# A change to a kernel

A Trainium2 kernel in Tile for eight cores. Each change is traced through the code before it is run; then its result is given, and at the end why.

## The inputs

From the reference program:

~~~python
kernel_name = 'mk_adaln_d1_jaxref_r4_e2a5cf'
~~~

The reference program's inputs, by name, type and shape, before any split over the cores:

~~~text
L0_attn_hidden_states: bfloat16 [4, 1024, 256]
L0_attn_Wq: bfloat16 [1024, 256]
L0_attn_Wk: bfloat16 [1024, 256]
L0_attn_Wv: bfloat16 [1024, 256]
L0_attn_Wa: bfloat16 [16, 256]
L0_attn_ba: bfloat16 [16]
L0_attn_Wb: bfloat16 [16, 256]
L0_attn_bb: bfloat16 [16]
L0_attn_conv_q_w: bfloat16 [1024, 1, 4]
L0_attn_conv_q_b: bfloat16 [1024]
L0_attn_conv_k_w: bfloat16 [1024, 1, 4]
L0_attn_conv_k_b: bfloat16 [1024]
L0_attn_conv_v_w: bfloat16 [1024, 1, 4]
L0_attn_conv_v_b: bfloat16 [1024]
L0_attn_Wg: bfloat16 [1024, 256]
L0_attn_bg: bfloat16 [1024]
L0_attn_Wo: bfloat16 [256, 1024]
L0_ffn_router_w: bfloat16 [8, 256]
L0_ffn_w1: bfloat16 [8, 512, 256]
L0_ffn_b1: bfloat16 [8, 512]
L0_ffn_w2: bfloat16 [8, 256, 512]
L0_ffn_b2: bfloat16 [8, 256]
L0_c: bfloat16 [4, 256]
L0_wmod: bfloat16 [256, 1536]
~~~

## The kernel

This version passes the check below.

~~~python
from concourse import mybir
import concourse.bass as bass
from concourse.replica_groups import get_hbm_peer
BF = mybir.dt.bfloat16
F32 = mybir.dt.float32
I32 = mybir.dt.int32
U16 = mybir.dt.uint16
ACT = mybir.ActivationFunctionType
ALU = mybir.AluOpType
AX = mybir.AxisListType
def input_shard_spec():
    ab = ("core_a", "core_b")
    return {
        "L0_attn_hidden_states": (ab, None, None),
        "L0_attn_Wq": ("hbm", None),
        "L0_attn_Wk": ("hbm", None),
        "L0_attn_Wv": ("hbm", None),
        "L0_attn_Wg": ("hbm", None),
        "L0_attn_Wa": ("hbm", None),
        "L0_attn_Wb": ("hbm", None),
        "L0_attn_ba": ("hbm",),
        "L0_attn_bb": ("hbm",),
        "L0_attn_conv_q_w": ("hbm", None, None),
        "L0_attn_conv_k_w": ("hbm", None, None),
        "L0_attn_conv_v_w": ("hbm", None, None),
        "L0_attn_conv_q_b": ("hbm",),
        "L0_attn_conv_k_b": ("hbm",),
        "L0_attn_conv_v_b": ("hbm",),
        "L0_attn_bg": ("hbm",),
        "L0_attn_Wo": (None, "hbm"),
        "L0_c": (ab, None),
    }
CLIP = 5.0
THR = 5.0
def kernel(tc, ins, outs):
    nc = tc.nc
    V, S, G, T = nc.vector, nc.scalar, nc.gpsimd, nc.tensor
    pid = nc.partition_id()
    x_in = ins["L0_attn_hidden_states"]
    NC_, NP, CH = 16, 4, 64
    U = NC_ * NP
    import contextlib
    es = contextlib.ExitStack()
    cst = es.enter_context(tc.sbuf_pool(name="cst", bufs=1))
    big = es.enter_context(tc.sbuf_pool(name="big", bufs=1))
    wk = es.enter_context(tc.sbuf_pool(name="wk", bufs=2))
    ps = es.enter_context(tc.psum_pool(name="ps", bufs=1))
    def psum(shape, dt=F32, tag="pt"):
        t = ps.tile([128, 512], F32, name=tag, tag=tag, bufs={"pt": 5, "pi": 3}[tag])
        n = 1
        for s in shape[1:]:
            n *= s
        v = t[:] if dt == F32 else t[:].bitcast(dt)
        v = v[:, 0:n]
        if len(shape) == 3:
            v = v.rearrange("p (a b) -> p a b", a=shape[1])
        elif len(shape) == 4:
            v = v.rearrange("p (a b c) -> p a b c", a=shape[1], b=shape[2])
        return v
    def q3(n):
        return ins[f"L0_attn_{n}"].rearrange("(a p) -> a p", p=128)
    crow = cst.tile([2, 128], BF, name="crow")
    nc.scalar.dma_start(out=crow[:], in_=ins["L0_c"][0].rearrange("(a p) -> a p", p=128))
    xt = big.tile([128, 8, 256], BF, name="xt", tag="xt")
    nc.sync.dma_start(out=xt[:, 0:4], in_=x_in[0, 0:512].rearrange("(a p) d -> p a d", p=128))
    wmod = big.tile([128, 2, 1536], BF, name="wmod", tag="sA")
    wmv = ins["L0_wmod"].rearrange("(a p) n -> p a n", p=128)
    nc.sync.dma_start(out=wmod[:, :, 0:512], in_=wmv[:, :, 0:512])
    WT_ = {}
    def load_w(n):
        WT_[n] = big.tile([128, 2, 512], BF, name=f"W{n}T", tag=f"W{n}T")
        nc.sync.dma_start_transpose(out=WT_[n][:], in_=ins[f"L0_attn_W{n}"][:, :])
    load_w("k")
    wab = cst.tile([16, 256], BF, name="wab")
    nc.scalar.dma_start(out=wab[0:8, :], in_=ins["L0_attn_Wa"][:, :])
    nc.scalar.dma_start(out=wab[8:16, :], in_=ins["L0_attn_Wb"][:, :])
    nc.sync.dma_start(out=xt[:, 4:8], in_=x_in[0, 512:1024].rearrange("(a p) d -> p a d", p=128))
    cw = {}
    for n in "kqv":
        cw[n] = cst.tile([128, 4, 4], BF, name=f"cw{n}")
    def load_cw(n):
        nc.sync.dma_start(out=cw[n][:], in_=ins[f"L0_attn_conv_{n}_w"].rearrange("(a p) o k -> p a (o k)", p=128))
    load_cw("k")
    brow = cst.tile([16, 128], BF, name="brow")
    for i, n in ((1, "conv_k_b"), (0, "conv_q_b"), (2, "conv_v_b"), (3, "bg")):
        nc.sync.dma_start(out=brow[4 * i:4 * i + 4, :], in_=q3(n))
    abb = cst.tile([1, 16], BF, name="abb")
    nc.sync.dma_start(out=abb[:, 0:8], in_=ins["L0_attn_ba"].rearrange("(o a) -> o a", o=1))
    nc.sync.dma_start(out=abb[:, 8:16], in_=ins["L0_attn_bb"].rearrange("(o a) -> o a", o=1))
    load_w("q")
    load_cw("q")
    load_w("v")
    load_cw("v")
    nc.sync.dma_start(out=wmod[:, :, 512:1536], in_=wmv[:, :, 512:1536])
    load_w("g")
    rwn = cst.tile([8, 256], BF, name="rwn")
    nc.sync.dma_start(out=rwn[:], in_=ins["L0_ffn_router_w"][:, :])
    b1n = cst.tile([32, 128], BF, name="b1n")
    nc.sync.dma_start(out=b1n[:], in_=ins["L0_ffn_b1"].rearrange("e (a p) -> (e a) p", p=128))
    b2n = cst.tile([8, 256], BF, name="b2n")
    nc.sync.dma_start(out=b2n[:], in_=ins["L0_ffn_b2"][:, :])
    hfi = pid % 2
    xo = []
    for h in range(2):
        xo.append(big.tile([128, 2, 256], BF, name=f"xo{h}"))
        nc.sync.dma_start(out=xo[h][:], in_=x_in[0, bass.ds(hfi * 256 + h * 512, 256), :].rearrange("(a p) d -> p a d", p=128))
    WoT = big.tile([128, 4, 256], BF, name="WoT")
    nc.sync.dma_start_transpose(out=WoT[:], in_=ins["L0_attn_Wo"][:, :])
    w1T = big.tile([128, 8, 2, 512], BF, name="w1T")
    w2a = big.tile([128, 4, 4, 256], BF, name="w2a")
    for e in range(8):
        nc.sync.dma_start_transpose(out=w1T[:, e], in_=ins["L0_ffn_w1"][e])
        if e < 4:
            nc.sync.dma_start_transpose(out=w2a[:, e], in_=ins["L0_ffn_w2"][e])
    w2T = [w2a, None]
    ident = cst.tile([128, 128], BF, name="ident")
    V.memset(ident[:], 0.0)
    G.affine_select(out=ident[:], in_=ident[:], compare_op=ALU.not_equal, fill=1.0, base=0,
                    pattern=[[-1, 128]], channel_multiplier=1)
    identf = cst.tile([128, 128], F32, name="identf")
    V.tensor_copy(identf[:], ident[:])
    id2 = cst.tile([128, 64], BF, name="id2")
    V.tensor_tensor(id2[:], ident[:, 0:64], ident[:, 64:128], op=ALU.add)
    ones = cst.tile([128, 64], BF, name="ones")
    V.memset(ones[:], 1.0)
    zer = cst.tile([128, 64], F32, name="zer")
    V.memset(zer[:], 0.0)
    epsc = cst.tile([128, 1], F32, name="epsc")
    V.memset(epsc[:], 1e-5)
    stmp = cst.tile([128, 32], BF, name="stmp")
    G.memset(stmp[:], 1.0)
    G.affine_select(out=stmp[:], in_=stmp[:], compare_op=ALU.is_ge, fill=0.0, base=0,
                    pattern=[[-4, 32]], channel_multiplier=1)
    G.affine_select(out=stmp[:], in_=stmp[:], compare_op=ALU.is_ge, fill=0.0, base=3,
                    pattern=[[4, 32]], channel_multiplier=-1)
    selc = cst.tile([128, 16], BF, name="selc")
    G.tensor_tensor(selc[:], stmp[:, 0:16], stmp[:, 16:32], op=ALU.add)
    dm = cst.tile([128, 4], F32, name="dm")
    V.tensor_reduce(dm[:], identf[:].rearrange("p (k a) -> p a k", a=4), axis=AX.X, op=ALU.add)
    e63 = cst.tile([128, 2, 64], F32, name="e63")
    V.tensor_copy(e63[:, 0], identf[:, 63:64].to_broadcast([128, 64]))
    V.tensor_copy(e63[:, 1], identf[:, 127:128].to_broadcast([128, 64]))
    def transp(dst, src, rows, cols):
        p = psum([128, rows], BF)
        T.transpose(p[0:cols, 0:rows], src, ident[0:rows, 0:rows])
        V.tensor_copy(dst, p[0:cols, 0:rows])
    cT = cst.tile([128, 2], BF, name="cT")
    csil = cst.tile([2, 128], BF, name="csil")
    S.activation(csil[:], crow[:], ACT.Silu)
    p = psum([128, 2], BF)
    T.transpose(p[:, 0:2], csil[:], ident[0:2, 0:2])
    S.copy(cT[:], p[:, 0:2])
    modc = cst.tile([128, 8], F32, name="modc")
    def mod_cols(i0, whichs):
        mp = psum([128, 4])
        for w_i, which in enumerate(whichs):
            for dt_ in range(2):
                col = which * 256 + dt_ * 128
                for kt in range(2):
                    T.matmul(mp[:, w_i * 2 + dt_:w_i * 2 + dt_ + 1], wmod[:, kt, col:col + 128], cT[:, kt:kt + 1],
                             start=(kt == 0), stop=(kt == 1))
        V.tensor_copy(modc[:, i0:i0 + 4], mp)
        V.tensor_scalar(modc[:, i0 + 2:i0 + 4], modc[:, i0 + 2:i0 + 4], 1.0, None, ALU.add)
    mod_cols(0, [0, 1])
    def layernorm_g(src, nt, dstT, off, sh_i, sc_i):
        mv = wk.tile([128, 8, 2], F32, name="mv")
        for t in range(nt):
            b6 = wk.tile([128, 6], F32, name="b6")
            V.bn_stats(b6[:], src[:, t])
            V.bn_aggr(mv[:, t], b6[:])
        rs = wk.tile([128, 8], F32, name="rs")
        S.activation(rs[:, 0:nt], mv[:, 0:nt, 1], ACT.Sqrt, bias=epsc[:])
        V.reciprocal(rs[:, 0:nt], rs[:, 0:nt])
        h0s = []
        for t in range(nt):
            h0 = wk.tile([128, 256], BF, name="h0", bufs=4)
            V.tensor_scalar(h0[:], src[:, t], mv[:, t, 0:1], rs[:, t:t + 1], ALU.subtract, ALU.mult)
            h0s.append(h0)
        yield
        for t in range(nt):
            h0 = h0s[t]
            p = psum([128, 2, 128], BF)
            for kt in range(2):
                T.transpose(p[:, kt], h0[:, kt * 128:(kt + 1) * 128], ident[:])
            for kt in range(2):
                dst = dstT[:, kt, off + t * 128:off + (t + 1) * 128]
                if kt == 0:
                    S.activation(dst, p[:, kt], ACT.Identity,
                                 bias=modc[:, sh_i + kt:sh_i + kt + 1], scale=modc[:, sc_i + kt:sc_i + kt + 1])
                else:
                    V.tensor_scalar(dst, p[:, kt], modc[:, sc_i + kt:sc_i + kt + 1], modc[:, sh_i + kt:sh_i + kt + 1],
                                    ALU.mult, ALU.add)
    def layernorm_T(*a):
        for _ in layernorm_g(*a):
            pass
    hT = big.tile([128, 2, 1024], BF, name="hT", tag="hT")
    layernorm_T(xt[:, 0:4], 4, hT, 0, 0, 2)
    bcol = cst.tile([128, 16], F32, name="bcol")
    transp(bcol[:], brow[:], 16, 128)
    wabT = cst.tile([128, 2, 2, 2, 4], BF, name="wabT")
    for kt in range(2):
        p = psum([128, 16], BF)
        T.transpose(p[:, 0:16], wab[:, kt * 128:(kt + 1) * 128], ident[0:16, 0:16])
        V.tensor_copy(wabT[:, kt].rearrange("p r a q -> p a q r"), p[:, 0:16].rearrange("p (a q r) -> p a q r", a=2, r=2))
    abbp = cst.tile([1, 2, 2, 4], BF, name="abbp")
    V.tensor_copy(abbp[:].rearrange("p r a q -> p a q r"), abb[:].rearrange("p (a q r) -> p a q r", a=2, r=2))
    KQ = [big.tile([128, 4, 2, 512], BF, name=f"KQ_{h}", tag=f"KQ{h}") for h in range(2)]
    vT = [big.tile([128, 4, 512], BF, name=f"vT_{h}", tag=f"vT{h}") for h in range(2)]
    gT = big.tile([128, 4, 1024], BF, name="gT")
    uT = {}
    for n, tg in (("k", "NG1"), ("q", "BP1"), ("v", "MQ1")):
        uT[n] = big.tile([128, 4, 1028], BF, name=f"u{n}", tag=tg)
        V.memset(uT[n][:, :, 0:3], 0.0)
    dst_of = {"k": lambda ct, hf: KQ[hf][:, ct, 0], "q": lambda ct, hf: KQ[hf][:, ct, 1], "v": lambda ct, hf: vT[hf][:, ct]}
    bi_of = {"q": 0, "k": 1, "v": 2}
    nev = [0]
    def proj_u(n, ct, hf):
        p = psum([128, 512])
        for kt in range(2):
            T.matmul(p, WT_[n][:, kt, ct * 128:(ct + 1) * 128], hT[:, kt, hf * 512:(hf + 1) * 512],
                     start=(kt == 0), stop=(kt == 1))
        d = uT[n][:, ct, 3 + hf * 512:3 + (hf + 1) * 512]
        if hf == 1 or (n == "k" and ct % 2 == 1):
            S.copy(d, p)
        else:
            V.tensor_copy(d, p)
    def make_dg(n):
        dgs = []
        dga = big.tile([128, 4, 4, 128], BF, name=f"dg{n}", tag={"k": "X", "v": "UW", "q": "Y"}[n])
        for ct in range(4):
            dg = dga[:, ct]
            G.tensor_tensor(dg, ident[:].unsqueeze(1).to_broadcast([128, 4, 128]),
                            cw[n][:, ct].unsqueeze(2).to_broadcast([128, 4, 128]), op=ALU.mult)
            dgs.append(dg)
        return dgs
    def conv(n, dgs, ct, hf):
        p = psum([128, 512])
        for j in range(4):
            T.matmul(p, dgs[ct][:, j], uT[n][:, ct, hf * 512 + j:hf * 512 + j + 512], start=(j == 0), stop=(j == 3))
        bi = bi_of[n]
        S.activation(dst_of[n](ct, hf), p, ACT.Silu, bias=bcol[:, bi * 4 + ct:bi * 4 + ct + 1])
    def project(n, hfs, dgs):
        tiles = [(ct, hf) for hf in hfs for ct in range(4)]
        proj_u(n, *tiles[0])
        for i in range(len(tiles)):
            if i + 1 < len(tiles):
                proj_u(n, *tiles[i + 1])
            conv(n, dgs, *tiles[i])
            yield
    def run(g, n=None):
        for i, _ in enumerate(g):
            if n is not None and i + 1 >= n:
                return
    def weave(main, fill, per):
        acc = 0.0
        for _ in main:
            acc += per
            while acc >= 1.0:
                acc -= 1.0
                next(fill, None)
    def chain(*gs):
        for g in gs:
            yield from g
    def project_g(hf):
        for ct in range(4):
            p = psum([128, 512])
            for kt in range(2):
                T.matmul(p, WT_["g"][:, kt, ct * 128:(ct + 1) * 128], hT[:, kt, hf * 512:(hf + 1) * 512],
                         start=(kt == 0), stop=(kt == 1))
            S.activation(gT[:, ct, hf * 512:(hf + 1) * 512], p, ACT.Silu, bias=bcol[:, 12 + ct:13 + ct])
            yield
    dgk = make_dg("k")
    run(project("k", [0], dgk))
    dgq = make_dg("q")
    pq0 = project("q", [0], dgq)
    run(pq0, 1)
    layernorm_T(xt[:, 4:8], 4, hT, 512, 0, 2)
    run(pq0, 1)
    zp = psum([128, 16, 8])
    for r in range(2):
        for c in range(16):
            for kt in range(2):
                T.matmul(zp[r * 64:(r + 1) * 64, c], hT[:, kt, c * 64:(c + 1) * 64], wabT[:, kt, r].rearrange("p a q -> p (a q)"),
                         start=(kt == 0), stop=(kt == 1))
    zb = psum([128, 8])
    for r in range(2):
        T.matmul(zb[r * 64:(r + 1) * 64], ones[0:1, 0:64], abbp[:, r].rearrange("p a q -> p (a q)"), start=True, stop=True)
    zbs = cst.tile([128, 8], F32, name="zbs")
    V.tensor_copy(zbs[:], zb)
    zs = cst.tile([128, 16, 8], F32, name="zs")
    V.tensor_tensor(zs[:], zp, zbs[:].unsqueeze(1).to_broadcast([128, 16, 8]), op=ALU.add)
    ab = cst.tile([128, 16, 2, 4], F32, name="ab")
    S.activation(ab[:], zs[:].rearrange("p c (a q) -> p c a q", a=2), ACT.Sigmoid)
    al2 = cst.tile([128, 2, 16, 4], F32, name="al2")
    aT = cst.tile([128, 2, 64], F32, name="aT")
    aH = cst.tile([128, 2, 64], BF, name="aH")
    Yx = cst.tile([128, 2, 4, 64], BF, name="Yx")
    GT = cst.tile([64, 2, 64], F32, name="GT")
    YG = cst.tile([64, 2, 4, 64], BF, name="YG")
    Gam = cst.tile([128, 64], F32, name="Gam")
    gamh = cst.tile([128, 64], BF, name="gamh")
    gcb = cst.tile([128, 64], F32, name="gcb")
    def alpha_chain():
        V.tensor_copy(al2[:], ab[:, :, 0].unsqueeze(1).to_broadcast([128, 2, 16, 4]))
        yield
        p = psum([128, 128])
        T.transpose(p, al2[:].rearrange("p a c q -> p (a c q)"), identf[:])
        V.tensor_copy(aT[:].rearrange("p a b -> p (a b)"), p)
        V.tensor_copy(aH[:], aT[:])
        V.tensor_tensor(aH[64:128], aT[64:128], aH[64:128], op=ALU.subtract)
        V.memset(aH[:, :, 0:1], 0.0)
        for r in range(2):
            V.tensor_tensor_scan(GT[:, r], aT[0:64, r], zer[0:64], 1.0, ALU.mult, ALU.add)
        yield
        p = psum([128, 64])
        T.transpose(p, GT[:].rearrange("p a b -> p (a b)"), identf[0:64, 0:64])
        V.tensor_copy(Gam[:], p)
        V.tensor_copy(gamh[:], Gam[:])
        yield
        p = psum([128, 64])
        T.matmul(p, e63[:].rearrange("p a b -> p (a b)"), Gam[:], start=True, stop=True)
        V.tensor_copy(gcb[:], p)
        for r in range(2):
            V.tensor_tensor(Yx[:, r], aH[:, r].unsqueeze(1).to_broadcast([128, 4, 64]),
                            dm[:].unsqueeze(2).to_broadcast([128, 4, 64]), op=ALU.mult)
            V.tensor_tensor(YG[:, r], GT[:, r].unsqueeze(1).to_broadcast([64, 4, 64]),
                            dm[0:64].unsqueeze(2).to_broadcast([64, 4, 64]), op=ALU.mult)
        yield
    nrm = cst.tile([128, 64], F32, name="nrm")
    rw = cst.tile([128, 64], F32, name="rw")
    def norms(h):
        n2 = psum([128, 64])
        for ct in range(4):
            ksq = wk.tile([128, 512], BF, name="ksq", tag="kr")
            kk = KQ[h][:, ct, 0]
            G.tensor_tensor(ksq[:], kk, kk, op=ALU.mult)
            for c in range(8):
                for r in range(2):
                    T.matmul(n2[r * 64:(r + 1) * 64, c * 4 + ct:c * 4 + ct + 1],
                             ksq[r * 64:(r + 1) * 64, c * 64:(c + 1) * 64], ones[r * 64:(r + 1) * 64, 0:1],
                             start=True, stop=True)
            yield
        us = slice(h * 32, (h + 1) * 32)
        S.activation(nrm[:, us], n2[:, 0:32], ACT.Sqrt)
        V.tensor_scalar(nrm[:, us], nrm[:, us], 1e-12, None, ALU.max)
        V.reciprocal(rw[:, us], nrm[:, us])
        V.scalar_tensor_tensor(rw[:, us], rw[:, us], -1.0, rw[:, us], ALU.mult, ALU.mult)
        V.tensor_scalar(nrm[:, us], nrm[:, us], -1.0, None, ALU.mult)
        rv = rw[:, us].rearrange("p (c q) -> p c q", q=4)
        V.tensor_tensor(rv, rv, ab[:, h * 8:(h + 1) * 8, 1], op=ALU.mult)
    zm = {}
    LV = [2, 4, 8, 16, 32]
    mtmp = cst.tile([128, 64], BF, name="mtmp")
    for m in LV:
        mtmp = wk.tile([128, 64], BF, name="mtmp")
        G.memset(mtmp[:], 1.0)
        nb = 64 // m
        v = mtmp[:].rearrange("p (b c) -> p b c", c=m)
        G.affine_select(out=v, in_=v, compare_op=ALU.is_ge, fill=0.0, base=-m,
                        pattern=[[-2 * m, nb], [0, m]], channel_multiplier=1)
        G.affine_select(out=v, in_=v, compare_op=ALU.is_ge, fill=0.0, base=2 * m - 1,
                        pattern=[[2 * m, nb], [0, m]], channel_multiplier=-1)
        z = cst.tile([128, 32], BF, name=f"zm{m}")
        G.tensor_tensor(z[:], mtmp[:, 0:32], mtmp[:, 32:64], op=ALU.add)
        zm[m] = z
    ym = cst.tile([128, 64], BF, name="ym")
    ymt = wk.tile([128, 2, 32, 2], BF, name="ymt")
    G.memset(ymt[:], 0.0)
    yv = ymt[:].rearrange("p a b e -> p (a b) e")
    G.affine_select(out=yv[:, :, 1], in_=yv[:, :, 1], compare_op=ALU.not_equal, fill=1.0, base=0,
                    pattern=[[-2, 64]], channel_multiplier=1)
    G.tensor_tensor(ym[:].rearrange("p (b e) -> p b e", e=2), ymt[:, 0], ymt[:, 1], op=ALU.add)
    BP, NG, MQ, Dh, AB = ([None, None] for _ in range(5))
    kap = cst.tile([128, 64], F32, name="kap")
    kqd = [nc.dram_tensor(f"kqd{h}", [128, 4, 2, 512], BF) for h in range(2)]
    def gram(h):
        BP[h] = big.tile([128, 32, 3, 64], BF, name=f"BP_{h}", tag=f"BP{h}")
        NG[h] = big.tile([128, 32, 2, 64], BF, name=f"NG_{h}", tag=f"NG{h}")
        MQ[h] = big.tile([128, 32, 2, 64], BF, name=f"MQ_{h}", tag=f"MQ{h}")
        Dh[h] = big.tile([128, 32, 64], BF, name=f"D_{h}", tag=("xt", "vT0")[h])
        AB[h] = big.tile([128, 32, 2, 64], BF, name=f"AB_{h}", tag=("AB0", "KQ0")[h])
        nc.sync.dma_start(out=kqd[h][:, :, :, :], in_=KQ[h][:])
        for cc in range(4):
            c2 = h * 4 + cc
            ul = slice(cc * 8, cc * 8 + 8)
            ug = slice(c2 * 8, c2 * 8 + 8)
            p = psum([128, 2, 256])
            pg = psum([128, 2, 256])
            for k in range(2):
                c = 2 * c2 + k
                for r in range(2):
                    T.matmul(p[r * 64:(r + 1) * 64, k], selc[:, c:c + 1].to_broadcast([128, 64]), Yx[:, r].rearrange("p a b -> p (a b)"),
                             start=True, stop=True)
                    T.matmul(pg[r * 64:(r + 1) * 64, k], selc[0:64, c:c + 1].to_broadcast([64, 64]), YG[:, r].rearrange("p a b -> p (a b)"),
                             start=True, stop=True)
            dw = wk.tile([128, 8, 64], BF, name="dw")
            G.tensor_tensor(dw[:], id2[:].unsqueeze(1).to_broadcast([128, 8, 64]),
                            rw[:, ug].unsqueeze(2).to_broadcast([128, 8, 64]), op=ALU.mult)
            G.tensor_tensor(MQ[h][:, ul, 1], id2[:].unsqueeze(1).to_broadcast([128, 8, 64]),
                            gcb[:, ug].unsqueeze(2).to_broadcast([128, 8, 64]), op=ALU.mult)
            D = Dh[h][:, ul]
            V.tensor_tensor_scan(D.rearrange("p a b -> p (a b)"), p.rearrange("p a b -> p (a b)"),
                                 dw[:].rearrange("p a b -> p (a b)"), 0.0, ALU.mult, ALU.add)
            for k in range(2):
                c = 2 * c2 + k
                cx = slice((cc * 2 + k) * 64, (cc * 2 + k + 1) * 64)
                g = psum([128, 4, 2, 64])
                for q in range(4):
                    for r in range(2):
                        R = slice(r * 64, (r + 1) * 64)
                        T.matmul(g[R, q], KQ[h][R, q, 0, cx], KQ[h][R, q, :, cx],
                                 start=True, stop=True)
                V.tensor_tensor(BP[h][:, cc * 8 + k * 4:cc * 8 + k * 4 + 4, 0:2], g,
                                D[:, k * 4:(k + 1) * 4].unsqueeze(2).to_broadcast([128, 4, 2, 64]), op=ALU.mult)
            for k in range(2):
                c = 2 * c2 + k
                V.tensor_tensor(MQ[h][:, cc * 8 + k * 4:cc * 8 + k * 4 + 4, 0], KQ[h][:, :, 1, (cc * 2 + k) * 64:(cc * 2 + k + 1) * 64],
                                pg[:, k].rearrange("p (q t) -> p q t", q=4), op=ALU.mult)
            pk = psum([128, 8, 64], BF)
            pv = psum([128, 8, 64], BF)
            for k in range(2):
                cx = slice((cc * 2 + k) * 64, (cc * 2 + k + 1) * 64)
                for q in range(4):
                    for r in range(2):
                        R = slice(r * 64, (r + 1) * 64)
                        T.transpose(pk[R, k * 4 + q], KQ[h][R, q, 0, cx], ident[R, R])
                        T.transpose(pv[R, k * 4 + q], vT[h][R, q, cx], ident[R, R])
            kr = wk.tile([128, 8, 64], BF, name="kr")
            S.copy(kr[:], pk)
            S.activation(AB[h][:, ul, 1], pk, ACT.Abs)
            V.tensor_reduce(kap[:, ug], AB[h][:, ul, 1], axis=AX.X, op=ALU.max)
            V.tensor_tensor(BP[h][:, ul, 2], pk, D[:, :, 63:64].to_broadcast([128, 8, 64]), op=ALU.mult)
            G.tensor_tensor(NG[h][:, ul, 1], kr[:], gamh[:, ug].unsqueeze(2).to_broadcast([128, 8, 64]), op=ALU.mult)
            V.tensor_tensor(NG[h][:, ul, 0], pv, nrm[:, ug].unsqueeze(2).to_broadcast([128, 8, 64]), op=ALU.mult)
            yield
    ZB = {}
    Ys_ = [None, None]
    def halves(t, hh, m):
        return t.rearrange("p u (b h c) -> p u b h c", h=2, c=m)[:, :, :, hh]
    def inverse(h):
        X = big.tile([128, 32, 64], BF, name="X", tag="X")
        Y = big.tile([128, 32, 64], BF, name="Y", tag="Y")
        for gi in range(4):
            us = slice(gi * 8, gi * 8 + 8)
            G.tensor_tensor(Y[:, us], BP[h][:, us, 0], ym[:].unsqueeze(1).to_broadcast([128, 8, 64]), op=ALU.mult)
            V.tensor_tensor(Y[:, us], Y[:, us], id2[:].unsqueeze(1).to_broadcast([128, 8, 64]), op=ALU.add)
        for gi in range(2):
            p = psum([128, 16, 64], BF, tag="pi")
            for u in range(16):
                for r in range(2):
                    R = slice(r * 64, (r + 1) * 64)
                    T.transpose(p[R, u], Y[R, gi * 16 + u], ident[R, R])
            S.copy(X[:, gi * 16:gi * 16 + 16], p)
        def zstep(m, gi):
            us = slice(gi * 16, (gi + 1) * 16)
            Xf = halves(X[:, us], 0, m)
            ZB[m, gi] = big.tile([128, 16, 64], BF, name="ZB", tag="ZB", bufs=4)
            G.tensor_copy(ZB[m, gi][:], id2[:].unsqueeze(1).to_broadcast([128, 16, 64]))
            z = psum([128, 16, 32], tag="pi")
            for u in range(16):
                for r in range(2):
                    R = slice(r * 64, (r + 1) * 64)
                    T.matmul(z[R, u].rearrange("p (b c) -> p b c", c=m), BP[h][R, gi * 16 + u, 0], Xf[R, u],
                             start=True, stop=True)
            Zf = halves(ZB[m, gi][:], 0, m)
            if m == 32:
                V.copy_predicated(Zf[:, :, 0], zm[m][:].bitcast(U16).unsqueeze(1).to_broadcast([128, 16, 32]), z)
            else:
                V.copy_predicated(Zf, zm[m][:].bitcast(U16).rearrange("p (b c) -> p b c", c=m).unsqueeze(1).to_broadcast([128, 16, 32 // m, m]),
                                  z.rearrange("p u (b c) -> p u b c", c=m))
        def upd(m, gi):
            us = slice(gi * 16, (gi + 1) * 16)
            Xf, Ys, Zf = halves(X[:, us], 0, m), halves(Y[:, us], 1, m), halves(ZB[m, gi][:], 0, m)
            px = None
            if m < 32:
                px = psum([128, 16, 32], tag="pi")
                pm = px.rearrange("p u (b c) -> p u b c", c=m)
                for u in range(16):
                    for r in range(2):
                        R = slice(r * 64, (r + 1) * 64)
                        T.matmul(pm[R, u], Y[R, gi * 16 + u], Zf[R, u], start=True, stop=True)
                S.copy(Xf, pm)
            py = psum([128, 16, 32], tag="pi")
            pm = py.rearrange("p u (b c) -> p u b c", c=m)
            for u in range(16):
                for r in range(2):
                    R = slice(r * 64, (r + 1) * 64)
                    T.matmul(pm[R, u], ZB[m, gi][R, u], Ys[R, u], start=True, stop=True)
            S.copy(Ys, pm)
        Ys_[h] = Y
        yield
        zstep(2, 0)
        yield
        for m in LV:
            zstep(m, 1)
            yield
            upd(m, 0)
            yield
            if m < 32:
                zstep(m * 2, 0)
                yield
            upd(m, 1)
            yield
    Sst_ = [None]
    yg = [None, None]
    UWs = [None, None]
    WTs = [None, None]
    def mats(h, Y):
        WTs[h] = big.tile([128, 32, 64], BF, name="WTt", tag=("hT", "X")[h])
        UW = big.tile([128, 32, 2, 64], BF, name="UW", tag="UW")
        UWs[h] = UW
        for gi in range(8):
            p = psum([128, 4, 2, 64])
            for u in range(4):
                for r in range(2):
                    R = slice(r * 64, (r + 1) * 64)
                    T.matmul(p[R, u], Y[R, gi * 4 + u], NG[h][R, gi * 4 + u], start=True, stop=True)
            S.copy(UW[:, gi * 4:gi * 4 + 4], p)
        for gi in range(8):
            p = psum([128, 4, 2, 64])
            for u in range(4):
                for r in range(2):
                    R = slice(r * 64, (r + 1) * 64)
                    T.matmul(p[R, u], UW[R, gi * 4 + u, 1], BP[h][R, gi * 4 + u, 1:3], start=True, stop=True)
            mq = MQ[h][:, gi * 4:gi * 4 + 4]
            V.tensor_tensor(mq, mq, p, op=ALU.add)
    def mats_b(h, Y):
        for gi in range(4):
            p = psum([128, 8, 64])
            for u in range(8):
                for r in range(2):
                    R = slice(r * 64, (r + 1) * 64)
                    T.matmul(p[R, u], NG[h][R, gi * 8 + u, 1], Y[R, gi * 8 + u], start=True, stop=True)
            S.copy(WTs[h][:, gi * 8:gi * 8 + 8], p)
    def scan(h):
        UW = UWs[h]
        Sst = Sst_[0]
        for cl in range(8):
            c = h * 8 + cl
            sp = psum([128, 4, 64])
            for q in range(4):
                for r in range(2):
                    R = slice(r * 64, (r + 1) * 64)
                    u = cl * 4 + q
                    T.matmul(sp[R, q], BP[h][R, u, 2], UW[R, u, 0], start=(q == 0), stop=False, skip_group_check=True)
            for q in range(4):
                for r in range(2):
                    R = slice(r * 64, (r + 1) * 64)
                    u = cl * 4 + q
                    T.matmul(sp[R, q], MQ[h][R, u, 1], Sst[R, c, q], start=False, stop=(q == 3), skip_group_check=True)
            S.copy(Sst[:, c + 1], sp)
            if cl % 2 == 0:
                op = psum([128, 4, 2, 64])
            for q in range(4):
                for r in range(2):
                    R = slice(r * 64, (r + 1) * 64)
                    u = cl * 4 + q
                    T.matmul(op[R, q, cl % 2], Sst[R, c, q], MQ[h][R, u, 0], start=True, stop=False, skip_group_check=True)
                    T.matmul(op[R, q, cl % 2], UW[R, u, 0], BP[h][R, u, 1], start=False, stop=True, skip_group_check=True)
            if cl % 2 == 1:
                ts = slice((c - 1) * 64, (c + 1) * 64)
                tl = slice((cl - 1) * 64, (cl + 1) * 64)
                V.tensor_tensor(yg[h][:, :, tl], op.rearrange("p q k t -> p q (k t)"), gT[:, :, ts], op=ALU.mult)
                bound_up(h, cl // 2)
                if cl > 1:
                    bound_main(h, cl // 2 - 1)
            yield
    onesf = cst.tile([128, 64], F32, name="onesf")
    V.memset(onesf[:], 1.0)
    flags = [None, None]
    bst = [None, None]
    def bound_up(h, cc):
        UW, Sst = UWs[h], Sst_[0]
        if cc == 0:
            bst[h] = (wk.tile([128, 32, 2], F32, name="rc", bufs=1), wk.tile([128, 32], F32, name="smx", bufs=1))
        ul = slice(cc * 8, cc * 8 + 8)
        up = psum([128, 8, 64])
        for r in range(2):
            R = slice(r * 64, (r + 1) * 64)
            T.matmul(up[R], ident[R, R], UW[R, ul, 0], start=True, stop=False, skip_group_check=True)
        for k in range(8):
            for r in range(2):
                R = slice(r * 64, (r + 1) * 64)
                T.matmul(up[R, k], WTs[h][R, cc * 8 + k], Sst[R, h * 8 + cc * 2 + k // 4, k % 4], start=False, stop=(k == 7),
                         skip_group_check=True)
        ua = wk.tile([128, 8, 64], BF, name="ua", tag="kr")
        S.activation(ua[:], up, ACT.Abs)
        mu = wk.tile([128, 8], F32, name="mu")
        V.tensor_reduce(mu[:], ua[:], axis=AX.X, op=ALU.max)
        G.tensor_tensor(AB[h][:, ul, 0], ua[:], kap[:, h * 32 + cc * 8:h * 32 + cc * 8 + 8].unsqueeze(2).to_broadcast([128, 8, 64]),
                        op=ALU.mult)
        G.tensor_tensor(AB[h][:, ul, 1], AB[h][:, ul, 1], mu[:].unsqueeze(2).to_broadcast([128, 8, 64]), op=ALU.mult)
        V.tensor_reduce(bst[h][1][:, ul], Sst[:, h * 8 + cc * 2:h * 8 + cc * 2 + 2].rearrange("p c q i -> p (c q) i"),
                        axis=AX.X, op=ALU.max, apply_absolute_value=True)
    def bound_main(h, cc):
        rc = bst[h][0]
        for j in range(2):
            pb = psum([128, 4, 2, 64])
            for k in range(4):
                u = cc * 8 + j * 4 + k
                for r in range(2):
                    R = slice(r * 64, (r + 1) * 64)
                    T.matmul(pb[R, k], Dh[h][R, u], AB[h][R, u], start=True, stop=True)
            V.tensor_reduce(rc[:, cc * 8 + j * 4:cc * 8 + j * 4 + 4], pb, axis=AX.X, op=ALU.min)
    def bound_end(h):
        us = slice(h * 32, h * 32 + 32)
        rc, sm = bst[h]
        p = psum([128, 128])
        T.transpose(p[0:32], sm[:], identf[:])
        s2 = wk.tile([32, 2], F32, name="s2", bufs=1)
        V.tensor_reduce(s2[:], p[0:32].rearrange("p (r j) -> p r j", r=2), axis=AX.X, op=ALU.max)
        p = psum([128, 32])
        for r in range(2):
            T.matmul(p[r * 64:(r + 1) * 64], s2[:, r:r + 1].to_broadcast([32, 64]), identf[0:32, 0:32], start=True, stop=True)
        tb = wk.tile([128, 32], F32, name="tb", bufs=1)
        V.tensor_tensor(tb[:], p, Gam[:, us], op=ALU.mult)
        V.tensor_tensor(sm[:], rc[:, :, 0], rc[:, :, 1], op=ALU.max)
        V.tensor_tensor(tb[:], tb[:], sm[:], op=ALU.subtract)
        V.tensor_scalar(tb[:], tb[:], THR, 0.5, ALU.is_le, ALU.is_lt)
        bad = wk.tile([128, 8], F32, name="bad", bufs=1)
        V.tensor_reduce(bad[:], tb[:].rearrange("p (c q) -> p c q", q=4), axis=AX.X, op=ALU.add)
        p = psum([128, 8])
        T.matmul(p[0:1], onesf[:, 0:1], bad[:], start=True, stop=True)
        fl = cst.tile([1, 9], F32, name=f"fl{h}")
        V.tensor_copy(fl[:, 0:8], p[0:1])
        V.tensor_reduce(fl[:, 8:9], p[0:1], axis=AX.X, op=ALU.add)
        fli = cst.tile([1, 1], I32, name=f"fli{h}")
        V.tensor_copy(fli[:], fl[:, 8:9])
        flags[h] = (fl, fli)
    def guard(h):
        fl, fli = flags[h]
        Sst = Sst_[0]
        fv = nc.values_load(fli[0:1, 0:1], min_val=0, max_val=65536, skip_runtime_bounds_check_because="a count")
        with tc.If(fv > 0):
            if h == 0:
                s4 = big.tile([128, 2, 2, 4, 64], F32, name="s4", tag="hT")
                sc = [s4[:, 0], s4[:, 1]] + [big.tile([128, 2, 4, 64], F32, name=f"sc{i}", tag=i)[:] for i in ("WqT", "WvT")]
            else:
                sc = [big.tile([128, 2, 4, 64], F32, name=f"sc{i}", tag="ZB", bufs=4)[:] for i in range(4)]
            pA = psum([128, 2, 4, 64])
            pB = psum([128, 4, 64])
            pu, pv = pA[:, 0], pA[:, 1]
            po = pB[:, :, 0]
            sd = big.tile([128, 2, 4, 64], F32, name="sd", tag="att")
            S32, K32 = sc[0][:, 0], sc[0][:, 1]
            Q32, Abc = sc[1][:, 0], sc[1][:, 1]
            Wk, m1 = sc[2][:, 0], sc[2][:, 1]
            z, zmx = sc[3][:, 0], sc[3][:, 1]
            yo, wv = sd[:, 0], sd[:, 1]
            kqt = big.tile([128, 12, 64], BF, name="kqc", tag="WgT")
            kqc = kqt[:, 0:8].rearrange("p (q k) t -> p q k t", k=2)
            dirty = cst.tile([128, 1], F32, name=f"dirty{h}")
            run = cst.tile([1, 1], F32, name=f"run{h}")
            runi = cst.tile([1, 1], I32, name=f"runi{h}")
            V.memset(dirty[:], 0.0)
            with tc.For_i(0, 8) as cl:
                c = cl + h * 8
                V.tensor_tensor(run[:], fl[:, bass.ds(cl, 1)], dirty[0:1], op=ALU.add)
                V.tensor_copy(runi[:], run[:])
                rv = nc.values_load(runi[0:1, 0:1], min_val=0, max_val=65536, skip_runtime_bounds_check_because="a count")
                with tc.If(rv > 0):
                    nc.sync.dma_start(out=kqt[:, 0:8], in_=kqd[h][:, :, :, bass.ds(cl * 64, 64)].rearrange("p q k t -> p (q k) t"))
                    V.tensor_copy(kqt[:, 8:12], NG[h][:, bass.ds(cl * 4, 4), 0])
                    V.tensor_copy(K32, kqc[:, :, 0])
                    V.tensor_copy(Q32, kqc[:, :, 1])
                    V.tensor_copy(S32.unsqueeze(1), Sst[:, bass.ds(c, 1)])
                    V.memset(zmx, 0.0)
                    for src, dst in ((ab[:, bass.ds(c, 1), 0], Abc), (rw[:, bass.ds(c * 4, 4)], Wk)):
                        ac = wv[:, 0, 0:4]
                        V.tensor_copy(ac if dst is Wk else ac.unsqueeze(1), src)
                        V.tensor_tensor(m1, id2[:].unsqueeze(1).to_broadcast([128, 4, 64]),
                                        ac.unsqueeze(2).to_broadcast([128, 4, 64]), op=ALU.mult)
                        p = pB
                        for r in range(2):
                            R = slice(r * 64, (r + 1) * 64)
                            T.matmul(p[R], onesf[R], m1[R], start=True, stop=True)
                        V.tensor_copy(dst, p)
                    V.tensor_tensor(Wk, Wk, K32, op=ALU.mult)
                    with tc.For_i(0, 64) as t:
                        ic = wk.tile([128, 1], BF, name="ic")
                        V.tensor_copy(ic[:], id2[:, bass.ds(t, 1)])
                        kc, qc = wv[:, 0, 0:4], wv[:, 0, 4:8]
                        V.tensor_copy(kc.unsqueeze(2), K32[:, :, bass.ds(t, 1)])
                        V.tensor_copy(qc.unsqueeze(2), Q32[:, :, bass.ds(t, 1)])
                        for r in range(2):
                            R = slice(r * 64, (r + 1) * 64)
                            T.matmul(pv[R], ic[R].to_broadcast([64, 64]), kqt[R, 8:12],
                                     start=True, stop=True)
                            for q in range(4):
                                T.matmul(pu[R, q], kc[R, q:q + 1].to_broadcast([64, 64]), S32[R, q],
                                         start=True, stop=True)
                        V.tensor_tensor(m1, pu, Abc[:, :, bass.ds(t, 1)].to_broadcast([128, 4, 64]), op=ALU.mult)
                        V.tensor_tensor(m1, pv, m1, op=ALU.add)
                        V.tensor_tensor(m1, m1, Wk[:, :, bass.ds(t, 1)].to_broadcast([128, 4, 64]), op=ALU.mult)
                        V.tensor_tensor(z, S32, Abc[:, :, bass.ds(t, 1)].to_broadcast([128, 4, 64]), op=ALU.mult)
                        V.tensor_tensor(z, z, m1, op=ALU.add)
                        V.tensor_scalar(S32, z, CLIP, -CLIP, ALU.min, ALU.max)
                        V.tensor_tensor(z, z, z, op=ALU.mult)
                        V.tensor_tensor(zmx, zmx, z, op=ALU.max)
                        for r in range(2):
                            R = slice(r * 64, (r + 1) * 64)
                            for q in range(4):
                                T.matmul(po[R, q:q + 1], S32[R, q], qc[R, q:q + 1], start=True, stop=True)
                        V.tensor_copy(yo[:, :, bass.ds(t, 1)], po.unsqueeze(2))
                    V.tensor_copy(Sst[:, bass.ds(c + 1, 1)], S32.unsqueeze(1))
                    V.tensor_tensor(yg[h][:, :, bass.ds(cl * 64, 64)], yo, gT[:, :, bass.ds(c * 64, 64)], op=ALU.mult)
                    V.tensor_scalar(zmx, zmx, CLIP * CLIP, None, ALU.is_gt)
                    zr = wv[:, 0, 0:1]
                    V.tensor_reduce(zr, zmx.rearrange("p q i -> p (q i)"), axis=AX.X, op=ALU.add)
                    p = pB[:, 0, 0:1]
                    T.matmul(p[0:1], onesf[:, 0:1], zr, start=True, stop=True)
                    V.tensor_tensor(dirty[0:1], dirty[0:1], p[0:1], op=ALU.add)
    hx = pid % 2
    atts, rcv, obs = [None] * 2, [None] * 2, [None] * 2
    def attn_out(h):
        att = big.tile([128, 4, 256], BF, name=f"att{h}", tag="att")
        atts[h] = att
        rcv[h] = big.tile([128, 2, 256], BF, name=f"rcv{h}", tag="WkT")
        with tc.collective(replica_groups=[list(range(8))], shared_outs=[rcv[h][:]], sems=1, alternate_barrier_sems=True) as cc:
            for t in range(4):
                p = psum([128, 256])
                for q in range(4):
                    T.matmul(p, yg[h][:, q, t * 128:(t + 1) * 128], WoT[:, q], start=(q == 0), stop=(q == 3))
                V.tensor_tensor(att[:, t], p, gate[:, 0], op=ALU.mult)
            for arm in tc.SwitchCoreId([mybir.EngineType.Pool], n=128):
                par = arm.logical & 1
                peer = get_hbm_peer(arm.pa)
                cc.remote_dma(rcv[h][:], att[:, 2 - 2 * par:4 - 2 * par], remote_sem=cc.sems[0], pid=peer.peer_pid,
                              routing_id=peer.peer_routing_id, dma_engine_mask=peer.peer_dma_mask)
            cc.wait_inc(cc.sems[0], 16, acquire=[rcv[h][:]])
        V.tensor_tensor(xo[h][:], xo[h][:], att[:, bass.ds(hx * 2, 2)], op=ALU.add)
    sts = [None, None]
    def moe_a(h):
        x1 = big.tile([128, 2, 256], F32, name="x1", tag=("WqT", "WgT")[h])
        V.tensor_tensor(x1[:], xo[h][:], rcv[h][:], op=ALU.add)
        if h == 0:
            h2T = big.tile([128, 2, 256], BF, name="h2T", tag="WvT")
        else:
            h2T = big.tile([128, 2, 256], BF, name="h2T", tag="ZB", bufs=4)
        for _ in layernorm_g(x1, 2, h2T, 0, 4, 6):
            yield
        yield
        lp = psum([128, 2, 8])
        for t in range(2):
            for kt in range(2):
                T.matmul(lp[:, t], h2T[:, kt, t * 128:(t + 1) * 128], rwT[:, kt], start=(kt == 0), stop=(kt == 1))
        lg = wk.tile([128, 2, 8], F32, name="lg")
        V.tensor_copy(lg[:], lp)
        m8 = wk.tile([128, 2, 8], F32, name="m8")
        for t in range(2):
            V.max(m8[:, t], lg[:, t])
        msk = wk.tile([128, 2, 8], F32, name="msk")
        V.tensor_tensor(msk[:], lg[:], m8[:, :, 1:2].to_broadcast([128, 2, 8]), op=ALU.is_ge)
        V.tensor_tensor(lg[:], lg[:], m8[:, :, 0:1].to_broadcast([128, 2, 8]), op=ALU.subtract)
        S.activation(lg[:], lg[:], ACT.Exp)
        V.tensor_tensor(lg[:], lg[:], msk[:], op=ALU.mult)
        sm = wk.tile([128, 2], F32, name="sm")
        V.tensor_reduce(sm[:], lg[:], axis=AX.X, op=ALU.add)
        V.reciprocal(sm[:], sm[:])
        cmb = wk.tile([128, 2, 8], BF, name="cmb")
        V.tensor_tensor(cmb[:], lg[:], sm[:].unsqueeze(2).to_broadcast([128, 2, 8]), op=ALU.mult)
        st = dict(h=h, x1=x1, h2T=h2T, mids={})
        sts[h] = st
        moe_w1(st, 0)
        yield
        moe_w1(st, 1)
        combT = wk.tile([8, 256], BF, name="combT")
        p = psum([128, 2, 128], BF)
        for t in range(2):
            T.transpose(p[0:8, t], cmb[:, t], ident[:])
        V.tensor_copy(combT[:], p[0:8].rearrange("p a b -> p (a b)"))
        cbc = big.tile([128, 8, 256], BF, name="cbc", tag=("hT", "Y")[h])
        st["cbc"], st["combT"] = cbc, combT
        cb_pair(st, 0)
        fo = st["fo"] = [psum([128, 256], tag=("pt", "pi")[h]) for _ in range(2)]
        for t in range(2):
            T.matmul(fo[t], combT[:, t * 128:(t + 1) * 128], b2n[:], start=True, stop=False)
        yield
    def cb_pair(st, e):
        p = psum([128, 2, 256])
        for k in range(2):
            T.matmul(p[:, k], ident[0:8, e + k:e + k + 1].to_broadcast([8, 128]), st["combT"][:], start=True, stop=True)
        V.tensor_copy(st["cbc"][:, e:e + 2], p)
    def moe_w1(st, i):
        e, fp = i // 2, i % 2
        h2T = st["h2T"]
        p = psum([128, 2, 256])
        mid = st["mids"][i] = wk.tile([128, 2, 256], BF, name="mid", bufs=4)
        for f in range(2):
            ft = fp * 2 + f
            for kt in range(2):
                T.matmul(p[:, f], w1T[:, e, kt, ft * 128:(ft + 1) * 128], h2T[:, kt], start=(kt == 0), stop=(kt == 1))
        for f in range(2):
            ft = fp * 2 + f
            S.activation(mid[:, f], p[:, f], ACT.Gelu, bias=b1c[:, e * 4 + ft:e * 4 + ft + 1])
    def moe_e(h):
        st = sts[h]
        cbc, fo = st["cbc"], st["fo"]
        for i in range(16):
            e, fp = i // 2, i % 2
            mid = st["mids"].pop(i)
            V.tensor_tensor(mid[:], mid[:], cbc[:, e].unsqueeze(1).to_broadcast([128, 2, 256]), op=ALU.mult)
            if i + 2 < 16:
                moe_w1(st, i + 2)
            if e % 2 == 0 and e < 6 and fp == 1:
                cb_pair(st, e + 2)
            for f in range(2):
                ft = fp * 2 + f
                for t in range(2):
                    T.matmul(fo[t], mid[:, f, t * 128:(t + 1) * 128], w2T[e // 4][:, e % 4, ft], start=False,
                             stop=(e == 7 and ft == 3))
            yield
    def moe_b(h):
        st = sts[h]
        x1, fo = st["x1"], st["fo"]
        ob = big.tile([128, 2, 256], BF, name=f"ob{h}")
        for t in range(2):
            tmp = wk.tile([128, 256], F32, name="ftmp")
            V.tensor_tensor(tmp[:], fo[t], gate[:, 1], op=ALU.mult)
            V.tensor_tensor(ob[:, t], tmp[:], x1[:, t], op=ALU.add)
        obs[h] = ob
    def gather(h):
        ev = big.tile([128, 8, 2, 256], BF, name=f"ev{h}", tag=("NG0", "MQ0")[h])
        with tc.collective(replica_groups=[list(range(8))], shared_outs=[ev[:]], sems=1, alternate_barrier_sems=True) as cc:
            n = cc.remote_dma_broadcast_einops(ev[:], obs[h][:], remote_sem=cc.sems[0], repeat="R p a d -> S p R a d")
            cc.wait_inc(cc.sems[0], n, acquire=[ev[:]])
        o = outs[0].rearrange("b (h f a p) d -> h b p f a d", h=2, f=2, a=2)
        for b in range(4):
            eng = nc.sync if h == 0 or b % 2 == 0 else nc.scalar
            eng.dma_start(out=o[h, b], in_=ev[:, 2 * b:2 * b + 2])
    dgv = make_dg("v")
    pv0 = project("v", [0], dgv)
    al = alpha_chain()
    next(al)
    qv0 = chain(pq0, pv0)
    weave(norms(0), qv0, 1.0)
    weave(al, qv0, 1.0)
    run(qv0)
    weave(gram(0), chain(project("k", [1], dgk), project("q", [1], dgq), project("v", [1], dgv)), 3.0)
    run(norms(1))
    def gr1g():
        pg = chain(project_g(0), project_g(1))
        for _ in gram(1):
            yield
            next(pg, None)
            yield
            next(pg, None)
            yield
        yield from pg
    fl0 = gr1g()
    weave(inverse(0), fl0, 0.6)
    run(fl0)
    mats(0, Ys_[0])
    mats_b(0, Ys_[0])
    mod_cols(4, [3, 4])
    b1c = cst.tile([128, 32], F32, name="b1c")
    transp(b1c[:], b1n[:], 32, 128)
    rwT = cst.tile([128, 2, 8], BF, name="rwT")
    for kt in range(2):
        transp(rwT[:, kt], rwn[:, kt * 128:(kt + 1) * 128], 8, 128)
    gate = cst.tile([128, 2, 256], F32, name="gate")
    for i, which in enumerate([2, 5]):
        p = psum([128, 256])
        for kt in range(2):
            T.matmul(p, cT[:, kt:kt + 1].to_broadcast([128, 128]), wmod[:, kt, which * 256:(which + 1) * 256],
                     start=(kt == 0), stop=(kt == 1))
        sg = wk.tile([128, 256], F32, name="sg", tag="ftmp")
        V.tensor_scalar(sg[:], p, 0.0, 2.0, ALU.is_ge, ALU.mult)
        V.tensor_scalar(sg[:], sg[:], -1.0, None, ALU.add)
        S.activation(gate[:, i], p, ACT.Abs)
        V.tensor_scalar(gate[:, i], gate[:, i], 0.25, None, ALU.max)
        V.tensor_tensor(gate[:, i], gate[:, i], sg[:], op=ALU.mult)
    Sst = big.tile([128, 17, 4, 64], BF, name="Sst", tag="sA")
    Sst_[0] = Sst
    V.memset(Sst[:, 0], 0.0)
    yg[0] = big.tile([128, 4, 512], BF, name="yg0", tag="vT1")
    inv1 = inverse(1)
    weave(scan(0), inv1, 1.0)
    bound_main(0, 3)
    bound_end(0)
    w2T[1] = big.tile([128, 4, 4, 256], BF, name="w2b", tag="KQ1")
    for e in range(4, 8):
        nc.sync.dma_start_transpose(out=w2T[1][:, e - 4], in_=ins["L0_ffn_w2"][e])
    run(inv1, 5)
    guard(0)
    attn_out(0)
    run(inv1, 3)
    weave(moe_a(0), inv1, 1.0)
    m0 = moe_e(0)
    weave(inv1, m0, 1.0)
    yg[1] = big.tile([128, 4, 512], BF, name="yg1", tag="xt")
    mats(1, Ys_[1])
    mats_b(1, Ys_[1])
    weave(scan(1), m0, 0.5)
    bound_main(1, 3)
    bound_end(1)
    run(m0, 2)
    guard(1)
    attn_out(1)
    run(m0, 4)
    weave(moe_a(1), m0, 1.0)
    run(m0)
    moe_b(0)
    m1 = moe_e(1)
    run(m1, 2)
    gather(0)
    run(m1)
    moe_b(1)
    gather(1)
    es.close()
~~~

## The check

Each version is built for the chip and then run in the instruction-level simulator with its race detector on. The run must end, and the outputs must be finite and agree with the reference within bounds. A version can fail by a data race, a semaphore race, a deadlock, NaN or inf, wrong values, a read of memory that it has not written, or a refusal by the build. The simulator fills memory that was never written with NaN and refuses most reads of bytes that still belong to an earlier tile. Tile gives a tile its slot at its first write; tiles of one tag take their slots in the order in which the code first writes them, while other ready work may be reordered; a deadlock over slots is found when the kernel is built. The race detector takes semaphore waits and drains, with what follows from them, as order. Queue order serves between TensorE's matmuls and transposes, except in the row-tile case below; on another engine it does not order a compute instruction's write after an earlier compute instruction's read, whatever the distance. It also counts as data races, when nothing orders them, two engines on one PSUM bank and 32-partition quadrant, reads included; two matmuls from different row tiles of one tiling mode into one bank and quadrant; and two Pool instructions in which different Q7 cores both read or both write the same 16 partitions, the cores being counted from each operand's start partition. A wait on an engine's compute instruction covers its earlier compute instructions. Most reads of SBUF or PSUM bytes last written under another tensor's name are refused, padding included.

## Change 1, to the kernel above

~~~diff
--- before.py
+++ after.py
@@ -251,6 +251,11 @@
         for i, _ in enumerate(g):
             if n is not None and i + 1 >= n:
                 return
+    def run_n(g, n):
+        for _ in range(n):
+            if next(g, 1) == 1:
+                return
+            yield
     def weave(main, fill, per):
         acc = 0.0
         for _ in main:
@@ -836,20 +841,21 @@
     weave(norms(0), qv0, 1.0)
     weave(al, qv0, 1.0)
     run(qv0)
-    weave(gram(0), chain(project("k", [1], dgk), project("q", [1], dgq), project("v", [1], dgv)), 3.0)
-    run(norms(1))
-    def gr1g():
-        pg = chain(project_g(0), project_g(1))
-        for _ in gram(1):
-            yield
-            next(pg, None)
-            yield
-            next(pg, None)
-            yield
-        yield from pg
-    fl0 = gr1g()
-    weave(inverse(0), fl0, 0.6)
+    def alt(a, b):
+        a, b = iter(a), iter(b)
+        done = 0
+        while done < 2:
+            done = 0
+            for g in (a, b):
+                if next(g, 1) == 1:
+                    done += 1
+                else:
+                    yield
+    weave(gram(0), chain(project("k", [1], dgk), project("q", [1], dgq)), 2.0)
+    fl0 = chain(alt(norms(1), project("v", [1], dgv)), alt(gram(1), project_g(0)))
+    weave(inverse(0), fl0, 0.8)
     run(fl0)
+    pg1 = project_g(1)
     mats(0, Ys_[0])
     mats_b(0, Ys_[0])
     mod_cols(4, [3, 4])
@@ -881,10 +887,11 @@
     w2T[1] = big.tile([128, 4, 4, 256], BF, name="w2b", tag="KQ1")
     for e in range(4, 8):
         nc.sync.dma_start_transpose(out=w2T[1][:, e - 4], in_=ins["L0_ffn_w2"][e])
-    run(inv1, 5)
+    weave(run_n(inv1, 5), pg1, 0.4)
     guard(0)
     attn_out(0)
-    run(inv1, 3)
+    weave(run_n(inv1, 3), pg1, 1.0)
+    run(pg1)
     weave(moe_a(0), inv1, 1.0)
     m0 = moe_e(0)
     weave(inv1, m0, 1.0)
~~~

### Trace

1. The hunks, in order.
 - Hunk 1 adds `run_n(g, n)`, a generator that advances `g` up to `n` times. It touches no memory itself.
 - Hunk 2a adds `alt(a, b)`, a round-robin over two generators.
 - Hunk 2b: the weave of `gram(0)` drops `project("v",[1])` and its rate falls from 3.0 to 2.0. Tags involved: X (`dgk`), Y (`dgq`), UW (`dgv`), NG1/BP1/MQ1 (`uT`).
 - Hunk 2c: `fl0` becomes `norms(1)` alternated with `project("v",[1])`, then `gram(1)` alternated with `project_g(0)`. It is woven into `inverse(0)` at 0.8.
 - Hunk 2d: `pg1 = project_g(1)` is created but not advanced before `mats(0)`. It touches `hT` columns 512:1024 (tag hT), `WT_["g"]` (tag WgT), PSUM tag pt, and `gT` columns 512:1024.
 - Hunk 3: `run(inv1, 5)` and `run(inv1, 3)` become weaves with `pg1`, around `guard(0)` and `attn_out(0)`. `run(pg1)` follows.

2. `run_n`: `if next(g, 1) == 1: return`. The generators yield None, and `None == 1` is false, so only exhaustion returns. Five trips advance `inv1` five times, the same as the old `run(inv1, 5)`, which returns at `i + 1 >= n`. The three-step call matches likewise. This closes.

3. `alt`: `done` is reset each round, and the loop ends when both generators are exhausted in one round. For `norms(1)` (4 yields, then a tail) and `project("v",[1])` (4 yields), rounds 1 to 4 yield 8 times. Round 5 runs the tail of `norms`, which writes `nrm` and `rw`, and ends both. `gram(1)`, which reads `rw[:, ug]` and `nrm[:, ug]`, therefore starts after them.

4. The `gram(0)` weave: is everything of `project("k",[1])` and `project("q",[1])` traced? `gram` yields 4 times, and 4 × 2.0 = 8 advances. The two generators have 4 tiles each, each yielding after its `conv`, so all 8 convs are traced. `inverse(0)` then takes tag X over from `dgk` and tag Y over from `dgq`, and both have had their last reader. This closes on `conv(n, dgs, *tiles[i])` preceding each yield.

5. Moved v work: `dgv` (tag UW) and `uv` (tag MQ1) now live into `inverse(0)`. Their successors are `UW` in `mats(0)`, after `run(fl0)`, and `MQ[1]` in `gram(1)`, after the first `alt`. `KQ[1]` is complete before `norms(1)` begins, and `vT[1]` is written before `gram(1)` reads it. `AB[1]` (tag KQ0) and `Dh[1]` (tag vT0) succeed tiles read last by `gram(0)`, which is finished.

6. Rate 0.8: `inverse` yields 1 + 1 + 4·4 + 3 = 21 times, giving about 16 advances. `fl0` yields 8 + 8 = 16, and `run(fl0)` takes the rest. After that, `project_g(0)` is complete and `gT[:, :, 0:512]` is written. `scan(0)` reads `ts` within 0..512, so gT is covered there. `scan(1)` reads 512:1024, after `run(pg1)`. No unwritten read arises in gT.

7. Now `project_g(1)`. Its matmuls read `hT[:, kt, hf * 512:(hf + 1) * 512]` with hf = 1, for ct 0..3. Who else uses tag hT in between? `mats(0, ...)` has `WTs[h] = big.tile([128, 32, 64], BF, name="WTt", tag=("hT", "X")[h])`, which for h = 0 is tag hT in pool `big` with `bufs=1`. Its first write is `S.copy(WTs[h][:, gi * 8:gi * 8 + 8], p)` in `mats_b(0)`. That is traced before any step of `pg1`: the first advance comes in the weave after `scan(0)`, `bound_main(0, 3)` and `bound_end(0)`.
 In the earlier version, `project_g(1)` sat inside `fl0` and was exhausted by `run(fl0)`, so the old tile's last reader preceded `mats`.

8. Is that merely a wait that reordering resolves? A tile's release depends on all its accessors. `WTt` therefore cannot get the single hT slot until the eight matmuls of `pg1` have read `hT`. Could the scheduler hoist those matmuls ahead of `mats_b`? Their operands `hT` and `WgT` are ready early, but each writes a fresh `psum([128, 512])` of tag pt, which has 5 slots. Tiles of one tag are first written in code order. The pt tiles of `mats_b(0)`, `mod_cols(4, ...)`, the transposes, the gates and all of `scan(0)` come before those of `pg1`.

9. Walk the pt tiles with WTt blocked. `mats_b(0)` makes four: gi 0..3. Each is filled by matmuls from `NG` and `Y`, and each waits for its `S.copy` into `WTs[0]`, which cannot run. Four of the five slots are held. The fifth can cycle through `mod_cols` and the small transposes at best. In `scan(0)`, cl = 0, `sp` is evacuated by `S.copy(Sst[:, c + 1], sp)`, and then `op` takes the fifth slot and lives until cl = 1. At cl = 1 a new `sp` needs another slot, but `op` is released only by the gT multiply, traced after the later `T.matmul(op[R, q, cl % 2], Sst[R, c, q], ...)` with c = 1.
 Does `op` depend on that new `sp`? Its own matmuls need only `Sst[..., 1]`, already written, so `op` might still drain if its work runs first. But the next `sp` is first in tag order, and after it comes `up` in `bound_up(0, 0)`.

10. Even granting that slack, `up` must be written before any pt tile of `pg1`, and its group reads `T.matmul(up[R, k], WTs[h][R, cc * 8 + k], ...)`. `WTs[0]` never has data, so `up` never reaches `S.activation(ua[:], up, ACT.Abs)` and is never released. With four `mats_b` tiles and `up` held, all five slots are taken. The cycle is: WTt waits for release of `hT`; that waits for the `pg1` matmuls; those wait for pt slots behind `mats_b` and `up`; these wait for WTt. No order of ready work breaks it.

11. A second site: `guard(0)` allocates `kqt` with `tag="WgT"` and `s4` with `tag="hT"`. The weave at 0.4 over five steps advances `pg1` once or twice before `guard(0)` (0.4, 0.8, 1.2, 0.6, about 1.0). The remaining ct tiles read `WT_["g"]` after `kqt` is traced in the `tc.If`, so the WgT slot has the same inversion. It is met later than the first.

12. Could this surface instead as a read of another tile's bytes? That would need `WTt` to take the slot while `hT` still has readers. The release rule forbids it, so the failure is a slot wait at build rather than a stale read. SBUF space does not grow: no tile is added or resized.

13. Ranking: the hT inversion in `mats_b(0)` is certain on every schedule and comes first; the WgT inversion in `guard(0)` is second. The generator counts, the v move and gT coverage all close. The forecast is a build that finds a deadlock over slots: `WTt` waits for a tile whose remaining readers stand behind it in the pt order.

Verdict before the run: it deadlocks (chance of passing: 3 in 100).

### Result

The version deadlocked.

~~~text
concourse.bass_interp.DeadlockException: Deadlock detected!
Tile WTt_2582 (needed by I-2761, InstTensorCopy from kernel.py::539) is waiting for a slot of tag 'hT' of pool 'big' (bufs=1); all of that tag's slots are held by hT_216.
Tile pt_3072 (needed by I-3073, InstMatmult from kernel.py::550) is waiting for a slot of tag 'pt' (without tag= or offset=, a tile's tag is its name) of pool 'ps' (bufs=5); all of that tag's slots are held by pt_2744, pt_2762, pt_2780, pt_2798, pt_3010.
If the tiles on a line above must be live at the same time, raise bufs= for their tag or give some of them another tag.
Core 0, ins I-3013, InstMatmult from kernel.py::589 deadlocked waiting for instruction I-2761, InstTensorCopy from kernel.py::539 to complete in instruction I-3013
Core 0, ins I-3014, InstMatmult from kernel.py::589 deadlocked waiting for instruction I-2761, InstTensorCopy from kernel.py::539 to complete in instruction I-3014
Core 0, ins I-3014, InstMatmult from kernel.py::589 deadlocked waiting for instruction I-3013, InstMatmult from kernel.py::589 to start in instruction I-3014
Core 0, ins I-3015, InstMatmult from kernel.py::589 deadlocked waiting for instruction I-3013, InstMatmult from kernel.py::589 to start in instruction I-3015
Core 0, ins I-3016, InstMatmult from kernel.py::589 deadlocked waiting for instruction I-3014, InstMatmu
~~~

## Trying a fix

Steps 7 to 10: WTt_2582 waits for hT_216; pt_2744, pt_2762, pt_2780, pt_2798 are the four `mats_b` tiles and pt_3010 is `up`. `WTt` can succeed `KQ_1` instead. Step 11 names the twin: `pg1` must end before `guard(0)` takes WgT and hT.

~~~diff
--- before.py
+++ after.py
@@ -512,5 +512,5 @@
     WTs = [None, None]
     def mats(h, Y):
-        WTs[h] = big.tile([128, 32, 64], BF, name="WTt", tag=("hT", "X")[h])
+        WTs[h] = big.tile([128, 32, 64], BF, name="WTt", tag=("KQ1", "X")[h])
         UW = big.tile([128, 32, 2, 64], BF, name="UW", tag="UW")
         UWs[h] = UW
@@ -888,5 +888,5 @@
     for e in range(4, 8):
         nc.sync.dma_start_transpose(out=w2T[1][:, e - 4], in_=ins["L0_ffn_w2"][e])
-    weave(run_n(inv1, 5), pg1, 0.4)
+    weave(run_n(inv1, 5), pg1, 1.0)
     guard(0)
     attn_out(0)
~~~

`KQ_1` has its last readers in `gram(1)`, and `w2b` is first written after `scan(0)`, so `WTt` fits between them; 4096 bytes sit in an 8192-byte slot and no space is added. After 8 of its 21 steps `inv1` has 13 left, so five steps trace all four of `pg1` before `guard(0)`. The later `w2b` transposes stay ahead of the send. The main risk is a fault hidden by the deadlock. Chance of passing: 87 in 100.

The patched version passed the check.

The run confirms the forecast and shows no hidden fault; the patched version was not run on a chip. The patch cures both inversions, though neither hunk was tested alone. It gives up `pg1` as filler after `attn_out(0)`, where the weave now only advances `inv1` and `run(pg1)` does nothing, and `w2b` must wait for `WTt`. Exhausting `pg1` before `mats(0)` is another place, at the price of the whole postponement.

## Why change 1 failed

The rule is the check's: tiles of one tag are first written in code order, and a tile gets its slot at its first write. A tile's remaining readers must therefore not need slots of a second tag whose holders wait for that tile's successor. Before the change, `run(fl0)` exhausted `project_g(1)` ahead of `mats(0)`, so neither tag was taken over while it still had readers.

On a chip. The build stops while the instructions are being ordered, so no program exists and nothing reaches a chip.

The trace in hindsight. The forecast was right. Step 7 decided it by finding the postponed reads traced behind the successor's first write; steps 8 to 10 built the cycle that the message lists.

The recounts of steps 4 and 6 hold: 21 yields of `inverse`, 16 advances at 0.8, 16 yields of `fl0`. In step 11, "once or twice" comes out as twice, leaving ct 2 and 3.

Step 9's doubt whether `op` drains is likely settled: if the fifth holder is `up`, the slot had been given back before it.

Step 11's fault, the WgT slot in `guard(0)`, was not run by itself. The patched version lacks it, because five advances at rate 1.0 trace all four tiles of `pg1` before `guard(0)`.

To carry over. When a generator that reads a tile is postponed, find every later tile that takes over that tile's tag. If its first write is traced before the postponed reads, check whether those reads need slots of another tag whose holders wait for that write.
